# A change to a kernel

A Trainium2 kernel in raw Bass. Each change is traced through the code before it is run; then its result is given, and at the end why.

## The kernel

This version passes the check below. Parts that the changes do not touch are left out, as marked.

~~~python
import concourse.bass as bass
from concourse import mybir
from contextlib import ExitStack
FP32 = mybir.dt.float32
FP32R = mybir.dt.float32r
BF16 = mybir.dt.bfloat16
I32 = mybir.dt.int32
U32 = mybir.dt.uint32
ALU = mybir.AluOpType
ACT = mybir.ActivationFunctionType
AX = mybir.AxisListType
EPS = 1e-5
P = 128
def build(nc, x, adj, nodemask, weight, w_ih, w_hh, b_ih, b_hh, gate_w, gate_b, w1, b1, w2, b2, gamma, beta, out):
    B, N, D = x.shape
    L = weight.shape[0]
    E, _, F = w1.shape
    K = 2
    C = N // P
    FC = F // P
    T = B * N
    S = 2
    G = B // S
    ST = S * L
# ... lines 25 to 31 stand in the diff
    SKIP = 1 << 20
    RING = 4
    LOADS = 8
    dispatched = nc.dram_tensor("dispatched", [E * REGION + P, ROW], FP32, kind="Internal").ap()
    result = nc.dram_tensor("result", [K * T, D], FP32, kind="Internal").ap()
    ctx = ExitStack()
    with ctx:
        def sb(name, shape, dt=FP32):
            return ctx.enter_context(nc.sbuf_tensor(name, shape, dt))
        def sem(name):
            return ctx.enter_context(nc.semaphore(name))
        ident = sb("ident", [P, P])
        lower = sb("lower", [P, P], BF16)
        ones = sb("ones", [P, P], BF16)
# ... lines 46 to 48 left out
        pad = sb("pad", [P, ROW])
# ... lines 50 to 65 left out
        base_e = sb("base_e", [P, E])
        adj_raw = [sb(f"adj_raw{s}", [P, C, N]) for s in range(S)]
        edges_all = sb("edges_all", [P, S * C * N], FP32R)
        edges = [edges_all[:, s * C * N:(s + 1) * C * N].rearrange("p (c n) -> p c n", c=C) for s in range(S)]
        h = [sb(f"h{s}", [P, N]) for s in range(S)]
        halves = sb("halves", [P, S, 4, N], FP32R)
        h_hi, h_lo = ([halves[:, s, i, :] for s in range(S)] for i in (0, 1))
        ht_hi, ht_lo = ([halves[:, s, i, :].rearrange("p (c d) -> p c d", c=C) for s in range(S)] for i in (2, 3))
        agg_hi = sb("agg_hi", [P, N], FP32R)
        agg_lo = sb("agg_lo", [P, N], FP32R)
        r_sb = sb("r_sb", [P, N])
        z_sb = sb("z_sb", [P, N])
        n_sb = sb("n_sb", [P, N])
        t_sb = sb("t_sb", [P, N])
        d_sb = sb("d_sb", [P, N])
# ... lines 81 to 87 left out
        payload = [sb(f"payload{s}", [P, C, K, ROW]) for s in range(S)]
        xfT = sb("xfT", [P, N])
# ... lines 90 to 94 left out
        both = sb("both", [P, C * E], BF16)
# ... lines 96 to 100 left out
        region_e = sb("region_e", [P, E])
        tile_at = sb("tile_at", [P, 2])
        tile_late = sb("tile_late", [P, 2])
        taken = sb("taken", [P, E + 1])
        open_e = sb("open_e", [P, E])
        passed_e = sb("passed_e", [P, E])
        count_i = sb("count_i", [P, E], I32)
        count_f = sb("count_f", [P, E])
        tiles_e = sb("tiles_e", [P, E])
        tile_end = sb("tile_end", [P, E])
        no_more = sb("no_more", [P, E])
        ended = sb("ended", [P, 2, E])
        ended_tiles = sb("ended_tiles", [P, 2, E])
        tile_expert = sb("tile_expert", [P, 2])
        tile_first = sb("tile_first", [P, 2])
        tile_row = sb("tile_row", [P, 2])
        clipped = sb("clipped", [P, 2, 2])
        tile_map = xn[0][0:1, :, :].rearrange("o c d -> o (c d)").bitcast(I32)
        MAP_ROWS = 2 * P
        assert EARLY <= P < TILES <= 2 * P
        pad_rows = sb("pad_rows", [1, E], I32)
        bias_raw = sb("bias_raw", [E, F + D])
        bias_hi = sb("bias_hi", [E, F + D], FP32R)
        bias_lo = bias_raw
        two_rows = sb("two_rows", [P, P], FP32R)
        b1_parts = edges_all
# ... lines 127 to 141 stand in the diff
        weight_raw = [r_sb[:, l * D:(l + 1) * D] for l in range(4)] + [z_sb[:, 0:D]]
        weightT = [n_sb[:, l * D:(l + 1) * D] for l in range(4)] + [z_sb[:, D:2 * D]]
        w_ih_raw = t_sb[:, 0:3 * D].rearrange("p (g e) -> p g e", g=3)
        w_hh_raw = xfT[:, 0:3 * D].rearrange("p (g e) -> p g e", g=3)
        w_ihT = d_sb[:, 0:3 * D]
        raw = [payload[0][:, :, :, :].rearrange("p c k r -> p (c k r)")[:, 0:1024],
               payload[1][:, :, :, :].rearrange("p c k r -> p (c k r)")[:, 0:1024]]
        bank = [ctx.enter_context(nc.psum_tensor(f"bank{i}", [P, 512], FP32)) for i in range(8)]
        ps_agg, ps_r, ps_z, ps_in, ps_hn, ps_t, ps_prep, ps_post = bank
        w2_flat = w2_parts[:, :, :, :].rearrange("p c i d -> p (c i d)")
        fused_bank = [ps_t, ps_in, ps_post, ps_r, ps_z]
        post_bank = [ps_post, ps_prep]
        ps_y = bank[0:RING]
        ps_up, ps_hid, ps_down, ps_xs = bank[0:2], bank[2:4], bank[4:6], bank[6:8]
# ... lines 156 to 190 left out
        mapping, mapped, map_done, map_ready = sem("mapping"), sem("mapped"), sem("map_done"), sem("map_ready")
        padded = sem("padded")
        pool_held = sem("pool_held")
        slot_loaded = [sem(f"slot_loaded{u}") for u in range(SLOTS)]
        xs_t_done, xs_hi_ready, xs_lo_ready, up_done, hid_ready = (sem(n) for n in ("xs_t_done", "xs_hi_ready", "xs_lo_ready", "up_done", "hid_ready"))
        hid_t_done, hid_hi_ready, hid_lo_ready, down_done, res_part, res_ready = (sem(n) for n in ("hid_t_done", "hid_hi_ready", "hid_lo_ready", "down_done", "res_part", "res_ready"))
        res_sent = [sem(f"res_sent{u}") for u in range(SLOTS)]
# ... lines 198 to 209 left out
            (3, "a"): ["logits 0"], (3, "b"): ["chosen 0"],
            (4, "a"): ["places 0"], (4, "b"): ["slots 0"],
            (5, "a"): ["logits 1"], (5, "b"): ["chosen 1"],
            (6, "a"): ["places 1"], (6, "b"): ["slots 1"],
            (7, "a"): ["prep_stats 1"], (7, "b"): ["edges 0"],
            (8, "a"): ["edges 1", "prep_moments 1"], (8, "b"): ["edges 2"],
            (9, "a"): ["x1"], (9, "b"): ["edges 3"]}
        POST_RSTD, PREP_RSTD = {1: 0, 2: 1}, {2: 0, 8: 1}
        POST_NORM, PREP_NORM = {1: 0, 2: 1}, {3: 0, 9: 1}
        POST_T, POST_GATE, POST_COUNT = {2: 0, 3: 1}, {3: 0, 4: 1}, {4: 0, 6: 1}
        POST_COPY, POST_WEIGHT = {2: 0, 3: 1}, {4: 0, 6: 1}
        SEND = {4: (0, 0), 5: (0, 1), 6: (1, 0), 7: (1, 1)}
        assert S == 2 and ST == 10
# ... lines 223 to 228 stand in the diff
                return w1.rearrange("e h f -> h e f")[:, half * 4:half * 4 + 4, :]
            return w2.rearrange("e (c p) d -> p (e c) d", p=P)[:, half * 8:half * 8 + 8, :]
        def before(g, k, first, last):
            if k == 0 and first:
                return None
            return g * ST + (k - 1), (k - 1) % S, (g if k else g - 1), (k - 1) % ST >= ST - S, not (last and k > 0)
        def expert_parts(i):
            half = i % (LOADS // 2)
            if i < LOADS // 2:
                return w1_hi[:, half * 1024:(half + 1) * 1024], w1_lo[:, half * 1024:(half + 1) * 1024]
            return tuple(w2_parts[:, half * 8:half * 8 + 8, part, :] for part in range(2))
        def raw_piece(i):
            return raw[i % 2] if i < LOADS // 2 else raw[i % 2].rearrange("p (a d) -> p a d", d=D)
        def groups(eng, step):
            for k in range(ST):
                step(0, k, True, False)
            with eng.Fori(1, G - 1) as g:
                for k in range(ST):
# ... lines 247 to 265 stand in the diff
                skip_runtime_bounds_check_because="sums of counts from 0 on that the shapes bound, or clipped to these bounds on the chip")
            return loaded
        def tile_values(eng, at, n, most):
            return map_values(eng, tile_map[0:1, bass.ds(at, n)], most)
        def batches(eng, unit):
            first, turns = RING + 1, (B - 3 - (RING + 1)) // RING
            for b in range(-3, first):
                unit(b, b)
            with eng.Fori(0, turns) as i:
                for q in range(RING):
                    unit(i * RING + (first + q), first + q)
            for b in range(first + turns * RING, B + 2):
                unit(b, b)
        @block.sync
        def _(sp):
            x_rows = x.rearrange("b (c p) d -> p (b c) d", p=P)
            sp.dma_start(x1[:, 0:S * C, :], x_rows[:, 0:S * C, :]).then_inc(loaded_x0, 16)
            sp.dma_start(r_sb[:, :].rearrange("p (l e) -> p l e", l=4), weight[0:4, :, :].rearrange("l d e -> d l e")).then_inc(loaded_weights, 16)
# ... lines 284 to 296 left out
            sp.dma_start(dispatched[E * REGION:E * REGION + P, :], pad[:, :]).then_inc(padded, 16)
            for dst, src in ((gate_b_sb, gate_b), (gamma_sb, gamma), (beta_sb, beta)):
                sp.dma_start(dst[:, :], src.rearrange("(a n) -> a n", a=1).to_broadcast([P, src.shape[0]])).then_inc(loaded_consts, 16)
# ... lines 300 to 308 left out
            for part, row in ((bias_hi[:, :].bitcast(FP32), 0), (bias_lo[:, :], 32)):
                for parts, at, width in ((b1_parts, 0, F), (b2_parts, F, D)):
                    sp.dma_start(parts[row:row + 1, :].bitcast(FP32).rearrange("o (e f) -> o e f", e=E), part[:, at:at + width]).then_inc(bias_placed, 16)
            def load_slots(i, reused):
                for u in range(SLOTS):
                    if reused:
                        sp.wait_ge(res_sent[u], i * 2 * 16)
                    for j, row in enumerate(tile_values(sp, i * (2 * SLOTS) + (2 * u + MAP_ROWS), 2, E * REGION)):
                        sp.dma_start(slot[u][:, j, :], dispatched[bass.ds(row, P), :]).then_inc(slot_loaded[u], 16)
            sp.wait_ge(map_ready, 1)
# ... lines 319 to 321 left out
            sp.wait_ge(map_ready, 2)
            for e in range(0, E, 2):
                for row in map_values(sp, pad_rows[0:1, e:e + 2], E * REGION - P):
                    sp.dma_start(dispatched[bass.ds(row, P), :], pad[:, :]).then_inc(padded, 16)
            with sp.Fori(1, EARLY // (2 * SLOTS)) as i:
                load_slots(i, True)
            sp.wait_ge(map_ready, 3)
# ... lines 329 to 331 left out
            with sp.Fori(EARLY // (2 * SLOTS), PAIRS // SLOTS) as i:
# ... lines 333 to 351 left out
        def _(pool):
            pool.memset(ident[:, :], 0.0).then_inc(consts_set, 1)
# ... lines 354 to 357 left out
            pool.affine_select(out=ident[:, :], in_=ident[:, :], compare_op=ALU.not_equal, fill=1.0, base=0,
# ... lines 359 to 363 left out
            pool.iota(base_e[:, :], [[REGION, E]], base=0, channel_multiplier=0, allow_small_or_imprecise_dtypes=True).then_inc(consts_set, 1)
            pool.iota(dest[:, :, :], [[P, B * C], [T, K]], base=0, channel_multiplier=1).then_inc(consts_set, 1)
            pool.iota(region_e[:, :], [[REGION, E]], base=0, channel_multiplier=0, allow_small_or_imprecise_dtypes=True).then_inc(consts_set, 1)
            pool.iota(tile_at[:, :], [[P, 2]], base=0, channel_multiplier=1, allow_small_or_imprecise_dtypes=True).then_inc(consts_set, 1)
            pool.iota(tile_late[:, :], [[P, 2]], base=-EARLY, channel_multiplier=1, allow_small_or_imprecise_dtypes=True).then_inc(consts_set, 1)
            pool.memset(no_more[:, :], 0.0).then_inc(consts_set, 1)
# ... lines 370 to 376 left out
            def rstd_of(i, summed, norm, powered, ready):
# ... lines 378 to 380 left out
                pool.tensor_tensor(norm[:, :, 0], norm[:, :, 0], norm[:, :, 1], ALU.mult).then_inc(ready, 1)
            def low_part(s, i):
                pool.wait_ge(h_hi_ready, i + 1)
                pool.tensor_tensor(h_lo[s], h[s][:, :], h_hi[s].bitcast(FP32), ALU.subtract).then_inc(h_lo_ready, 1)
# ... lines 385 to 388 left out
            def send_rows(g, s, half):
# ... lines 390 to 393 left out
                for c in range(half * C // 2, (half + 1) * C // 2):
                    for k in range(K):
                        pool.indirect_dma_start(
                            out=dispatched[:, :],
                            out_offset=bass.IndirectOffsetOnAxis(ap=slots[s][:, c * K + k:c * K + k + 1], axis=0),
                            in_=payload[s][:, c, k, :], in_offset=None).then_inc(row_sent[s], 16)
            def split_lo(i):
                hi, lo = expert_parts(i)
                pool.wait_ge(expert_hi_ready, i + 1)
                pool.tensor_tensor(lo, raw_piece(i), hi.bitcast(FP32), ALU.subtract).then_inc(experts_split, 1)
            def step(g, k, first, last):
# ... lines 405 to 416 left out
                if first and k == LOADS:
# ... lines 418 to 420 left out
                    pool.tensor_tensor(bias_raw[:, :], bias_raw[:, :], bias_hi[:, :].bitcast(FP32), ALU.subtract).then_inc(bias_split, 1)
# ... lines 422 to 427 left out
                low_part(s, s)
            groups(pool, step)
            pool.wait_ge(z_done, G * ST)
            pool.wait_ge(bias_split, 1)
            pool.memset(b1_parts[:, :].bitcast(FP32), 0.0).then_inc(bias_zeroed, 1)
            sent(G - 1)
            for s in range(S):
                rstd2_of(G - 1, s)
            pool.memset(b2_parts.bitcast(FP32), 0.0).then_inc(bias_zeroed, 1)
            for s in range(S):
                for half in range(2):
                    send_rows(G - 1, s, half)
            def hold(n, static):
# ... lines 441 to 447 stand in the diff
                pool.wait_ge(res_ready, p + 1)
                hold(p, static)
                for j in range(2):
                    pool.indirect_dma_start(
                        out=result[:, :], out_offset=bass.IndirectOffsetOnAxis(ap=slot[u][:, j, D + 1:D + 2].bitcast(U32), axis=0),
                        in_=res[u][:, j, :], in_offset=None, bounds_check=K * T - 1, oob_is_err=False).then_inc(res_sent[u], 16)
            pairs(pool, send_results)
            for u in range(SLOTS):
                pool.wait_ge(res_sent[u], PAIRS // SLOTS * 2 * 16)
            pool.sem_inc(results_in, 1)
            def norms(b, static):
                if 0 <= static < B:
                    rstd_of(b, norm3_ready, norm3[static % RING], power3_ready, rstd3_ready)
                if 0 <= static + 1 < B:
                    q = (static + 1) % RING
                    pool.tensor_tensor(x_beta[q], x1[:, bass.ds((b + 1) * C, C), :], beta_sb[:, None, :].to_broadcast([P, C, D]), ALU.add).then_inc(x_beta_ready, 1)
            batches(pool, norms)
        @block.tensor
        def _(pe):
# ... lines 467 to 474 left out
            pe.transpose(ps_agg[:, 0:nrow], rows[:, :], ident[0:nrow, 0:nrow]).then_inc(w_transposed, 1)
            pe.wait_ge(loaded_weights, 64)
            for i in range(3):
                pe.transpose(ps_in[:, i * D:(i + 1) * D], w_ih_raw[:, i, :], ident[:, :])
                last = pe.transpose(ps_hn[:, i * D:(i + 1) * D], w_hh_raw[:, i, :], ident[:, :])
            for l in range(L):
                last = pe.transpose((ps_r if l < 4 else ps_z)[:, (l % 4) * D:(l % 4 + 1) * D], weight_raw[l], ident[:, :])
# ... lines 482 to 500 left out
            def transpose_h(previous, half):
                st, s = previous[:2]
                pe.wait_ge(h_ready, st * 2 + half + 1)
                for c in range(half * C // 2, (half + 1) * C // 2):
                    last = pe.transpose(ps_t[:, c * P:(c + 1) * P], h[s][:, c * P:(c + 1) * P], ident[:, :])
                if half:
                    last.then_inc(t_done, 1)
            def transpose_prepared(g, s):
                pe.wait_ge(xn_ready, post_index(g, s) + 1)
                for c in range(C):
                    last = pe.transpose(ps_prep[:, c * P:(c + 1) * P], xn[s][:, c, :], ident[:, :])
                last.then_inc(prep_t_done, 1)
            def transpose_post(g, s):
                i = post_index(g, s)
                pe.wait_ge(payload_ready, i + 1)
                for c in range(C):
                    last = pe.transpose(post_bank[s][:, c * P:(c + 1) * P], payload[s][:, c, 0, 0:D], ident[:, :])
                last.then_inc(post_t_done, 1)
            def gate(g, s):
                i = post_index(g, s)
                pe.wait_ge(xfT_ready, i + 1)
                for c in range(C):
                    last = pe.matmul(post_bank[s][:, c * E:(c + 1) * E], lhsT=xfT[:, c * P:(c + 1) * P], rhs=gate_w_sb[:, :], start=True, stop=True)
# ... lines 524 to 533 left out
            def step(g, k, first, last):
# ... lines 535 to 541 left out
                if previous:
# ... lines 543 to 545 left out
                    elif k == 0:
# ... lines 547 to 562 left out
                if not (last and k == ST - 1):
                    if k == ST - 1:
                        pe.wait_ge(edges_ready[0], g + 2)
                    elif k + 1 < S:
# ... lines 567 to 585 left out
            for s in range(S):
                transpose_post(G - 1, s)
                if s:
                    count(G - 1, s - 1)
                gate(G - 1, s)
                if s == 0:
                    pe.wait_ge(mapped, 1)
                    for i in range(2):
                        last = pe.matmul(ps_agg[0:1, i * EARLY:(i + 1) * EARLY], lhsT=clipped[:, i, 0:1], rhs=ident[:, 0:EARLY], start=True, stop=True)
                    last.then_inc(map_done, 1)
            count(G - 1, S - 1)
            pe.wait_ge(map_ready, 2)
            pe.wait_ge(bias_placed, 4 * 16)
            pe.wait_ge(experts_split, LOADS)
            near = {}
            def load_experts(p, static):
                low, high = max(static - 2, 0), min(static + 2, PAIRS)
# ... lines 603 to 614 stand in the diff
                        pe.wait_ge(hid_ready, p - 1)
                    for j in range(2):
                        o = ps_up[q][:, j * F:(j + 1) * F]
                        hi, lo = (xs[q][:, j * P:(j + 1) * P] for xs in (xs_hi, xs_lo))
                        pe.matmul(o, lhsT=two_rows[:, :], rhs=b1_parts[:, bass.ds(e_up[j] * F, F)], start=True, stop=False)
                        pe.matmul(o, lhsT=lo, rhs=w1_hi[:, bass.ds(e_up[j] * F, F)], start=False, stop=False)
                        pe.matmul(o, lhsT=hi, rhs=w1_lo[:, bass.ds(e_up[j] * F, F)], start=False, stop=False)
                        last = pe.matmul(o, lhsT=hi, rhs=w1_hi[:, bass.ds(e_up[j] * F, F)], start=False, stop=True)
                    last.then_inc(up_done, 1)
                if hidden:
                    r = 1 - q
                    pe.wait_ge(hid_ready, p)
                    if static >= 3:
                        pe.wait_ge(hid_lo_ready, p - 2)
                    for j in range(2):
                        for c in range(FC):
                            last = pe.transpose(ps_hid[r][:, (j * FC + c) * P:(j * FC + c + 1) * P], hid[r][:, j, c * P:(c + 1) * P], ident[:, :])
# ... lines 632 to 638 stand in the diff
                        last = pe.transpose(ps_xs[q][:, j * P:(j + 1) * P], slot[u][:, j, 0:D], ident[:, :])
                    last.then_inc(xs_t_done, 1)
                if down:
                    pe.wait_ge(hid_lo_ready, p - 1)
                    if static >= 4:
                        pe.wait_ge(res_ready, p - 3)
                    for j in range(2):
                        o = ps_down[q][:, j * 2 * D:(j + 1) * 2 * D]
                        pe.matmul(o[:, 0:D], lhsT=two_rows[:, :], rhs=b2_parts[:, bass.ds(e_down[j] * D, D)], start=True, stop=False, skip_group_check=True)
                        for c in range(FC):
                            hi, lo = (x[q][:, (j * FC + c) * P:(j * FC + c + 1) * P] for x in (hid_hi, hid_lo))
                            at = e_down[j] * (FC * 2 * D) + c * 2 * D
# ... lines 651 to 665 stand in the diff
                    pe.wait_ge(loaded_y[q], (b - q) * (32 // RING) + 32)
                    if static >= RING:
                        pe.wait_ge(yn_ready, b + 1 - RING)
                    pe.matmul(ps_y[q][:, :], lhsT=ident[:, :], rhs=y0[q], start=True, stop=False)
                    pe.matmul(ps_y[q][:, :], lhsT=ident[:, :], rhs=y1[q], start=False, stop=False)
                    pe.wait_ge(xf_ready, b + 1)
                    pe.matmul(ps_y[q][:, :], lhsT=ident[:, :], rhs=xf[q], start=False, stop=True).then_inc(y_ready, 1)
            batches(pe, add_up)
        @block.scalar
        def _(act):
            def copy(o, i):
                return act.activation(o, i, ACT.Copy)
            act.dma_start(rows[0:3, :], b_ih.rearrange("(g f) -> g f", f=D)).then_inc(loaded_rows, 16)
            act.dma_start(rows[3:6, :], b_hh.rearrange("(g f) -> g f", f=D)).then_inc(loaded_rows, 16)
# ... lines 680 to 697 left out
            def post_norm(g, s):
                i = post_index(g, s)
                act.wait_ge(rstd2_ready, i + 1)
                normalised(lambda c: payload[s][:, c, :, 0:D],
                           lambda c: x1[:, bass.ds(i * C + c, 1), :].to_broadcast([P, K, D]), norm2[s]).then_inc(payload_ready, 1)
            def post_copy(g, s):
                i = post_index(g, s)
                act.wait_ge(post_t_done, i + 1)
                copy(xfT[:, :], post_bank[s][:, :]).then_inc(xfT_ready, 1)
            def gate_weights(g, s):
                i = post_index(g, s)
                act.wait_ge(both_ready, i + 1)
                act.activation(payload[s][:, :, :, D], margin[s][:, :, :], ACT.Sigmoid).then_inc(gate_weight_ready, 1)
            def step(g, k, first, last):
# ... lines 712 to 715 left out
                act.activation(r_sb[:, :], ps_r[:, :], ACT.Sigmoid, bias=bias_rz[:, 0:1]).then_inc(r_ready, 1)
                previous = before(g, k, first, last)
                if previous:
# ... lines 719 to 723 left out
                    elif followed:
# ... lines 725 to 727 left out
                act.activation(z_sb[:, :], ps_z[:, :], ACT.Sigmoid, bias=bias_rz[:, 1:2]).then_inc(z_ready, 1)
                act.wait_ge(pre_n_ready, st + 1)
                for i in range(2):
                    half = slice(i * N // 2, (i + 1) * N // 2)
                    act.activation(n_sb[:, half], t_sb[:, half], ACT.Tanh, bias=cols[:, 2:3]).then_inc(n_ready, 1)
# ... lines 733 to 748 left out
            copy(w_hh_hi[:, :], ps_hn[:, 0:3 * D]).then_inc(w_hi_ready, 1)
            prep_norm(0, 1)
            prepared(0, 0, 0)
            for l in range(L):
                act.wait_ge(w_fused, l + 1)
                copy(w_fused_hi[:, l, :], fused_bank[l][:, 0:3 * D]).then_inc(w_hi_ready, 1)
                if l == 1:
                    prepared(0, 1, 1)
            act.wait_ge(bias_ready, 1)
            split_agg(0)
            groups(act, step)
            for s in range(S):
                post_norm(G - 1, s)
# ... lines 762 to 768 stand in the diff
                    if static >= 2:
                        act.wait_ge(hid_t_done, p - 1)
                    act.activation(hid[q], ps_up[q][:, :].rearrange("p (j f) -> p j f", j=2), ACT.Relu).then_inc(hid_ready, 1)
                if 0 <= static - 1 < PAIRS:
                    r = 1 - q
                    act.wait_ge(hid_t_done, p)
                    if static >= 3:
                        act.wait_ge(down_done, p - 2)
                    copy(hid_hi[r], ps_hid[r][:, :]).then_inc(hid_hi_ready, 1)
                if 0 <= static + 2 < PAIRS:
                    act.wait_ge(xs_t_done, p + 3)
                    copy(xs_hi[q], ps_xs[q][:, 0:2 * P]).then_inc(xs_hi_ready, 1)
            pairs(act, unit)
            def norms(b, static):
                if 0 <= static + 1 < B:
# ... lines 784 to 786 left out
                    for c in range(C):
                        i = (b + 1) * C + c
                        last = act.activation(xf[q][:, c * D:(c + 1) * D], x1[:, bass.ds(i, 1), :], ACT.Identity,
# ... lines 790 to 799 left out
        def _(dve):
# ... lines 801 to 806 left out
            def moments(stat, norm, stat_ready, aggr_ready, ready, i):
# ... lines 808 to 813 left out
                v.tensor_scalar(norm[:, :, 0], norm[:, :, 0], -1.0, None, ALU.mult)
                v.tensor_scalar(norm[:, :, 1], norm[:, :, 1], EPS, None, ALU.add).then_inc(ready, 1)
# ... lines 816 to 826 left out
            def prepared(g, s, i):
                v.wait_ge(ht_hi_ready, i + 1)
                v.tensor_tensor(ht_lo[s], xn[s][:, :, :], ht_hi[s].bitcast(FP32), ALU.subtract).then_inc(ht_lo_ready, 1)
            def split_agg(st):
                v.wait_ge(agg_hi_ready, st + 1)
                v.tensor_tensor(agg_lo[:, :], ps_agg[:, :], agg_hi[:, :].bitcast(FP32), ALU.subtract).then_inc(agg_lo_ready, 1)
            def post_x1(g, s):
                i = post_index(g, s)
                v.wait_ge(t_done, g * ST + ST - S + s + 1)
                for c in range(C):
                    b = i * C + c
                    last = v.scalar_tensor_tensor(x1[:, bass.ds(b, 1), :], ps_t[:, c * P:(c + 1) * P], cols[:, bass.ds(6 + b, 1)],
                                                  x1[:, bass.ds(b, 1), :], ALU.mult, ALU.add)
                last.then_inc(x1_ready, 1)
            def post_dest(g, s):
                i = post_index(g, s)
                v.wait_ge(payload_ready, i + 1)
                v.tensor_copy(payload[s][:, :, :, D + 1].bitcast(I32), dest[:, bass.ds(i * C, C), :])
                v.tensor_copy(norm2_all[:, bass.ds(i * C, C), :], norm2[s][:, :, :])
            def post_gate(g, s, part):
                i = post_index(g, s)
                done = [ROUTE_STARTS[part]]
                def chain(ins, then_max=False):
                    done[0] += 1
                    ins.then_inc(route, 1)
                    v.wait_ge(route, i * ROUTE_STEPS + done[0])
                    if then_max:
                        v.memset(held[:, :], 0.0)
                if part == 0:
                    v.wait_ge(logits_done, i + 1)
                    chain(v.tensor_tensor(logits[:, :, :], post_bank[s][:, 0:C * E].rearrange("p (c e) -> p c e", c=C),
                                          gate_b_sb[:, None, :].to_broadcast([P, C, E]), ALU.add), True)
                    for c in range(C):
                        last = v.max(top[:, c, :], logits[:, c, :])
                    chain(last, True)
                elif part == 1:
                    v.tensor_tensor(margin[s][:, :, 0], top[:, :, 0], top[:, :, 1], ALU.subtract)
                    v.tensor_tensor(margin[s][:, :, 1], top[:, :, 1], top[:, :, 0], ALU.subtract)
                    for c in range(C):
                        last = v.max_index(top_at[:, c, :], top[:, c, :], logits[:, c, :])
                    chain(last)
                    chain(v.tensor_copy(chosen[:, :, :], top_at[:, :, 0:K]))
                    chain(v.tensor_tensor(onehot[:, :, :, :], iota_e[:, None, None, :].to_broadcast([P, C, K, E]),
                                          chosen[:, :, :, None].to_broadcast([P, C, K, E]), ALU.is_equal))
                    v.tensor_tensor(both[:, :].rearrange("p (c e) -> p c e", c=C), onehot[:, :, 0, :], onehot[:, :, 1, :], ALU.add).then_inc(both_ready, 1)
                elif part == 2:
                    v.wait_ge(prefix_done, i + 1)
                    chain(v.tensor_tensor(place[:, :, :], post_bank[s][:, 0:C * E].rearrange("p (c e) -> p c e", c=C),
                                          base_e[:, None, :].to_broadcast([P, C, E]), ALU.add))
                    chain(v.tensor_tensor(base_e[:, :], post_bank[s][:, C * E:(C + 1) * E], base_e[:, :], ALU.add))
                    for k in range(K):
                        last = v.tensor_tensor(picked[:, :, k, :], onehot[:, :, k, :], place[:, :, :], ALU.mult)
                    chain(last, True)
                else:
                    chain(v.tensor_reduce(slots_f[:, :, :], picked[:, :, :, :], AX.X, ALU.add))
                    v.tensor_copy(slots[s][:, :].rearrange("p (c k) -> p c k", c=C), slots_f[:, :, :]).then_inc(slots_ready, 1)
                assert done[0] == (*ROUTE_STARTS[1:], ROUTE_STEPS)[part]
            def extras(g, k, at, first, last):
                for work in VECTOR_WORK.get((k, at), []):
# ... lines 886 to 890 left out
                    elif name == "edges":
# ... lines 892 to 899 left out
                    elif name.startswith("prep"):
                        if not last:
                            (prep_stats if name == "prep_stats" else prep_moments)(g + 1, n)
                    elif not first:
# ... lines 904 to 909 left out
                if last and k == ST - 1 and at == "b":
# ... lines 911 to 913 left out
            def step(g, k, first, last):
                st = g * ST + k
                s = k % S
                halves_of = [slice(i * N // 2, (i + 1) * N // 2) for i in range(2)]
                v.wait_ge(r_ready, st + 1)
                v.scalar_tensor_tensor(t_sb[:, :], ps_hn[:, :], cols[:, 5:6], r_sb[:, :], ALU.add, ALU.mult).then_inc(rh_done, 1)
# ... lines 920 to 924 left out
                if previous:
                    pst, ps, pg, last_layer, followed = previous
                    if not last_layer:
                        v.wait_ge(ht_hi_ready, pst + 3)
                        v.tensor_tensor(ht_lo[ps], ps_t[:, :].rearrange("p (c d) -> p c d", c=C), ht_hi[ps].bitcast(FP32), ALU.subtract).then_inc(ht_lo_ready, 1)
                    elif followed:
# ... lines 931 to 933 left out
                v.tensor_tensor(t_sb[:, :], ps_in[:, :], t_sb[:, :], ALU.add).then_inc(pre_n_ready, 1)
                extras(g, k, "a", first, last)
                for i, half in enumerate(halves_of):
                    v.wait_ge(n_ready, st * 2 + i + 1)
                    v.tensor_tensor(d_sb[:, half], h[s][:, half], n_sb[:, half], ALU.subtract).then_inc(d_ready, 1)
                if not (last and k == ST - 1):
                    split_agg(st + 1)
                for i, half in enumerate(halves_of):
                    v.wait_ge(d_ready, st * 2 + i + 1)
                    v.tensor_tensor(d_sb[:, half], d_sb[:, half], z_sb[:, half], ALU.mult).then_inc(zd_ready, 1)
                for i, half in enumerate(halves_of):
                    v.wait_ge(zd_ready, st * 2 + i + 1)
                    v.tensor_tensor(h[s][:, half], n_sb[:, half], d_sb[:, half], ALU.add).then_inc(h_ready, 1)
# ... lines 947 to 955 left out
            v.tensor_copy(n_sb[:, :], ps_r[:, :]).then_inc(w_copied, 1)
            v.tensor_copy(weightT[4], ps_z[:, 0:D]).then_inc(w_copied, 1)
            v.wait_ge(bias_ready, 1)
            v.tensor_tensor(bias_rz[:, :], cols[:, 0:2], cols[:, 3:5], ALU.add).then_inc(w_copied, 1)
            v.wait_ge(w_hi_ready, 1)
            v.tensor_tensor(w_hh_lo[:, :], ps_hn[:, 0:3 * D], w_hh_hi[:, :].bitcast(FP32), ALU.subtract).then_inc(w_lo_ready, 1)
            v.wait_ge(loaded_adj[0], 16)
            make_edges(0, 0, slice(0, C)).then_inc(edges_ready[0], 1)
            prepared(0, 0, 0)
            for l in range(L):
                v.wait_ge(w_hi_ready, l + 2)
                v.tensor_tensor(w_fused_lo[:, l, :], fused_bank[l][:, 0:3 * D], w_fused_hi[:, l, :].bitcast(FP32), ALU.subtract).then_inc(w_lo_ready, 1)
                if l == 1:
                    prepared(0, 1, 1)
                if l == 2:
                    v.wait_ge(loaded_adj[1], 16)
                    make_edges(0, 1, slice(0, C)).then_inc(edges_ready[1], 1)
            split_agg(0)
            groups(v, step)
# ... lines 975 to 1017 stand in the diff
                if s == 0:
                    v.wait_ge(map_done, 1)
                    v.tensor_copy(tile_map[:, 0:EARLY], ps_agg[0:1, 0:EARLY])
                    v.tensor_copy(tile_map[:, MAP_ROWS:MAP_ROWS + EARLY], ps_agg[0:1, EARLY:2 * EARLY]).then_inc(map_ready, 1)
                for part in range(1, len(PARTS)):
# ... lines 1023 to 1030 stand in the diff
                    v.tensor_tensor(hid_lo[r], ps_hid[r][:, :], hid_hi[r].bitcast(FP32), ALU.subtract).then_inc(hid_lo_ready, 1)
                if 0 <= static + 2 < PAIRS:
                    v.wait_ge(xs_hi_ready, p + 3)
                    v.tensor_tensor(xs_lo[q], ps_xs[q][:, 0:2 * P], xs_hi[q].bitcast(FP32), ALU.subtract).then_inc(xs_lo_ready, 1)
                if 0 <= static - 2 < PAIRS:
                    u = (static - 2) % SLOTS
                    v.wait_ge(down_done, p - 1)
                    down = ps_down[q][:, :].rearrange("p (j i d) -> p j i d", j=2, i=2)
                    for j in range(2):
                        v.tensor_scalar(res[u][:, j, :], down[:, j, 0, :], slot[u][:, j, D:D + 1], None, ALU.mult).then_inc(res_part, 1)
                    for j in range(2):
# ... lines 1042 to 1048 stand in the diff
                if before:
                    v.wait_ge(yn_ready, b - 1)
                    v.tensor_tensor(final[r], final[r], gamma_sb[:, None, :].to_broadcast([P, C, D]), ALU.mult).then_inc(scaled_ready, 1)
                if now:
                    v.wait_ge(y_ready, b + 1)
                    v.memset(held[:, :], 0.0)
                    for c in range(C):
                        last = v.bn_stats(stat2[:, c, :], ps_y[q][:, c * D:(c + 1) * D])
                    last.then_inc(y_stats, 1)
                    v.wait_ge(y_stats, b + 1)
                    v.memset(held[:, :], 0.0)
                    for c in range(C):
                        last = v.bn_aggr(norm3[q][:, c, :], stat2[:, c, :])
                    last.then_inc(y_aggr, 1)
                if before:
                    v.wait_ge(scaled_ready, b - 1)
                    v.wait_ge(x_beta_ready, b - 1)
                    v.tensor_tensor(final[r], final[r], x_beta[r], ALU.add).then_inc(final_ready, 1)
                if now:
                    v.wait_ge(y_aggr, b + 1)
                    v.tensor_scalar(norm3[q][:, :, 0], norm3[q][:, :, 0], -1.0, None, ALU.mult)
                    v.tensor_scalar(norm3[q][:, :, 1], norm3[q][:, :, 1], EPS, None, ALU.add).then_inc(norm3_ready, 1)
# ... lines 1071 to 1088 left out
~~~

## The check

Each version is built for the chip and then run in the instruction-level simulator with its race detector on. The run must end, and the outputs must be finite and agree with the reference within bounds. A version can fail by a data race, a semaphore race, a deadlock, NaN or inf, wrong values, a read of memory that it has not written, or a refusal by the build. The simulator fills memory that was never written with NaN and refuses most reads of bytes that still belong to an earlier tile. The race detector takes semaphore waits and drains, with what follows from them, as order. Queue order serves between TensorE's matmuls and transposes, except in the row-tile case below; on another engine it does not order a compute instruction's write after an earlier compute instruction's read, whatever the distance. It also counts as data races, when nothing orders them, two engines on one PSUM bank and 32-partition quadrant, reads included; two matmuls from different row tiles of one tiling mode into one bank and quadrant; and two Pool instructions in which different Q7 cores both read or both write the same 16 partitions, the cores being counted from each operand's start partition. A wait on an engine's compute instruction covers its earlier compute instructions. Most reads of SBUF or PSUM bytes last written under another tensor's name are refused, padding included.

## Change 1, to the kernel above

~~~diff
--- before.py
+++ after.py
@@ -25,7 +25,7 @@
     ROW = D + 2
     REGION = T + P
     TILES = (K * T + E * (P - 1)) // P
-    SLOTS = 8
+    SLOTS = 12
     TILES += -TILES % (2 * SLOTS)
     PAIRS = TILES // 2
     EARLY = (K * (B - S) * N - E * (P - 1)) // P // (2 * SLOTS) * (2 * SLOTS)
@@ -127,15 +127,16 @@
         b2_parts = halves[:, 0, :, :].rearrange("p i n -> p (i n)")
         assert E * F == S * C * N and E * D == 4 * N
         room = [adj_raw[q][:, 1:4, :].rearrange("p c n -> p (c n)") for q in range(2)]
-        out_room = [r_sb, z_sb, n_sb, t_sb]
-        slot = [room[u % 2][:, u // 2 * 2 * ROW:(u // 2 + 1) * 2 * ROW].rearrange("p (j r) -> p j r", j=2) for u in range(SLOTS)]
+        out_room = [r_sb, z_sb, n_sb, t_sb, xfT, d_sb]
+        slot = [room[u % 2][:, u // 2 * 2 * ROW:(u // 2 + 1) * 2 * ROW].rearrange("p (j r) -> p j r", j=2) for u in range(SLOTS - 2)]
+        slot += [h[q][:, 0:2 * ROW].rearrange("p (j r) -> p j r", j=2) for q in range(2)]
         res = [out_room[u // 2][:, u % 2 * 2 * D:(u % 2 + 1) * 2 * D].rearrange("p (j d) -> p j d", j=2) for u in range(SLOTS)]
         hid = [adj_raw[q][:, 0, :].rearrange("p (j f) -> p j f", j=2) for q in range(2)]
         xs_hi, xs_lo = ([halves[:, 1, i, q * 2 * P:(q + 1) * 2 * P] for q in range(2)] for i in (0, 1))
         hid_hi = [halves[:, 1, 2, :], agg_hi[:, :]]
         hid_lo = [halves[:, 1, 3, :], agg_lo[:, :]]
         y0, y1 = ([edges_all[:, (k * 4 + q) * N:(k * 4 + q + 1) * N].bitcast(FP32) for q in range(RING)] for k in range(K))
-        xf = [h[0][:, :], h[1][:, :], xfT[:, :], d_sb[:, :]]
+        xf = [payload[q][:, :, :, :].rearrange("p c k r -> p (c k r)")[:, i * N:(i + 1) * N] for q in range(2) for i in range(2)]
         x_beta = [adj_raw[0][:, q, :].rearrange("p (c d) -> p c d", c=C) for q in range(RING)]
         final = [adj_raw[1][:, q, :].rearrange("p (c d) -> p c d", c=C) for q in range(RING)]
         norm3 = [sb(f"norm3{q}", [P, C, 2]) for q in range(RING)]
@@ -223,6 +224,8 @@
         CONSTS = 16
         ROUTE_STARTS = (0, 2, 5, 8)
         ROUTE_STEPS = 9
+        LATE_MAP = 8
+        assert LATE_MAP % 2 == 0 and LATE_MAP + 2 < SLOTS
         def w_piece(i):
             half = i % (LOADS // 2)
             if i < LOADS // 2:
@@ -247,19 +250,14 @@
                     step(g, k, False, False)
             for k in range(ST):
                 step(G - 1, k, False, True)
-        def pairs(eng, unit, late_map=None):
+        def pairs(eng, unit):
             for p in range(-2, SLOTS):
-                unit(p, p)
-            if late_map:
-                late_map()
+                unit(p, p, 0)
             with eng.Fori(1, PAIRS // SLOTS - 1) as i:
                 for u in range(SLOTS):
-                    unit(i * SLOTS + u, SLOTS + u)
+                    unit(i * SLOTS + u, SLOTS + u, i)
             for p in range(PAIRS - SLOTS, PAIRS + 2):
-                unit(p, p)
-        def loads_until(p, static):
-            u = static % SLOTS
-            return (p - u) * (2 * 16 // SLOTS) + 2 * 16
+                unit(p, p, PAIRS // SLOTS - 1)
         def map_values(eng, values, most):
             _, loaded = nc.values_load_multi_w_load_instructions(
                 values, engines=[eng.engine], min_val=0, max_val=most, bass_reorder=False,
@@ -441,7 +439,7 @@
                 if static:
                     pool.wait_ge(pool_held, n)
                 pool.tensor_tensor(held_pool[:, :], exponent[:, 0:1], exponent[:, 0:1], ALU.add).then_inc(pool_held, 1)
-            def send_results(p, static):
+            def send_results(p, static, turn):
                 if not 0 <= static < PAIRS:
                     return
                 u = static % SLOTS
@@ -603,12 +601,20 @@
                 values = tile_values(pe, p * 2 + 2 * (low - static), 2 * (high - low), E - 1)
                 near.clear()
                 near.update({low + n: values[2 * n:2 * n + 2] for n in range(high - low)})
-            def unit(p, static):
+            def unit(p, static, turn):
                 q = static % 2
                 up, hidden, down, rows_in = (0 <= static + ahead < PAIRS for ahead in (0, -1, -2, 2))
                 if static >= 0 and static % 2 == 0:
                     load_experts(p, static)
                 e_up, e_down = near.get(static), near.get(static - 2)
+                if static == LATE_MAP + 1:
+                    pe.wait_ge(xs_lo_ready, static + 1)
+                    pe.wait_ge(mapped, 2)
+                    for i in range(2):
+                        at = 2 * P + i * (TILES - EARLY)
+                        pe.matmul(bank[7][0:1, at:at + P - EARLY], lhsT=clipped[:, i, 0:1], rhs=ident[:, EARLY:P], start=True, stop=True)
+                        last = pe.matmul(bank[7][0:1, at + P - EARLY:at + TILES - EARLY], lhsT=clipped[:, i, 1:2], rhs=ident[:, 0:TILES - P], start=True, stop=True)
+                    last.then_inc(map_done, 1)
                 if up:
                     pe.wait_ge(xs_lo_ready, p + 1)
                     if static >= 2:
@@ -632,7 +638,11 @@
                     last.then_inc(hid_t_done, 1)
                 if rows_in:
                     u = (static + 2) % SLOTS
-                    pe.wait_ge(slot_loaded[u], loads_until(p + 2, static + 2))
+                    if static == LATE_MAP + 1:
+                        pe.wait_ge(map_ready, 3)
+                    if static >= 0:
+                        turn += (static % SLOTS + 2) // SLOTS
+                    pe.wait_ge(slot_loaded[u], turn * (2 * 16) + 2 * 16)
                     if static >= 0:
                         pe.wait_ge(xs_lo_ready, p + 1)
                     for j in range(2):
@@ -651,15 +661,7 @@
                             last = pe.matmul(o, lhsT=hi, rhs=w2_flat[:, bass.ds(at, 2 * D)], start=False, stop=(c == FC - 1), skip_group_check=True)
                             last = pe.matmul(o[:, 0:D], lhsT=lo, rhs=w2_flat[:, bass.ds(at, D)], start=False, stop=(c == FC - 1), skip_group_check=True)
                     last.then_inc(down_done, 1)
-            def late_map():
-                pe.wait_ge(mapped, 2)
-                for i in range(2):
-                    at = 2 * P + i * (TILES - EARLY)
-                    pe.matmul(bank[7][0:1, at:at + P - EARLY], lhsT=clipped[:, i, 0:1], rhs=ident[:, EARLY:P], start=True, stop=True)
-                    last = pe.matmul(bank[7][0:1, at + P - EARLY:at + TILES - EARLY], lhsT=clipped[:, i, 1:2], rhs=ident[:, 0:TILES - P], start=True, stop=True)
-                last.then_inc(map_done, 1)
-                pe.wait_ge(map_ready, 3)
-            pairs(pe, unit, late_map)
+            pairs(pe, unit)
             def add_up(b, static):
                 if 0 <= static < B:
                     q = static % RING
@@ -762,7 +764,7 @@
                 post_copy(G - 1, s)
             for s in range(S):
                 gate_weights(G - 1, s)
-            def unit(p, static):
+            def unit(p, static, turn):
                 q = static % 2
                 if 0 <= static < PAIRS:
                     act.wait_ge(up_done, p + 1)
@@ -975,43 +977,44 @@
             post_x1(G - 1, S - 1)
             post_stats(G - 1, S - 1)
             post_moments(G - 1, S - 1)
+            MAP_PARTS = 4
             steps = [0]
             def chain(ins):
                 steps[0] += 1
                 ins.then_inc(mapping, 1)
                 v.wait_ge(mapping, steps[0])
-            def map_tiles(late):
+            def map_tiles(late, part):
                 at = tile_late if late else tile_at
-                chain(v.tensor_tensor(count_f[:, :], base_e[:, :], region_e[:, :], ALU.subtract))
-                chain(v.tensor_scalar(count_i[:, :], count_f[:, :], float(P - 1 if late else 0), None, ALU.add))
-                chain(v.tensor_scalar(count_i[:, :], count_i[:, :], 7, None, ALU.arith_shift_right))
-                chain(v.tensor_copy(tiles_e[:, :], count_i[:, :]))
-                v.tensor_tensor(passed_e[:, :], tiles_e[:, :], taken[:, 1:E + 1], ALU.subtract)
-                chain(v.tensor_tensor(open_e[:, :], tiles_e[:, :], taken[:, 0:E], ALU.subtract))
-                chain(v.tensor_tensor_scan(tile_end[:, :], open_e[:, :], no_more[:, :], 0.0, ALU.add, ALU.add))
-                chain(v.tensor_tensor(ended[:, :, :], tile_end[:, None, :].to_broadcast([P, 2, E]), at[:, :, None].to_broadcast([P, 2, E]), ALU.is_le))
-                v.tensor_reduce(tile_expert[:, :], ended[:, :, :], AX.X, ALU.add)
-                chain(v.tensor_tensor(ended_tiles[:, :, :], ended[:, :, :], passed_e[:, None, :].to_broadcast([P, 2, E]), ALU.mult))
-                chain(v.tensor_reduce(tile_first[:, :], ended_tiles[:, :, :], AX.X, ALU.add))
-                chain(v.tensor_tensor(tile_first[:, :], at[:, :], tile_first[:, :], ALU.subtract))
-                chain(v.tensor_tensor(tile_first[:, :], tile_first[:, :], taken[:, 0:1].to_broadcast([P, 2]), ALU.add))
-                chain(v.tensor_scalar(tile_first[:, :], tile_first[:, :], float(P), None, ALU.mult))
-                chain(v.scalar_tensor_tensor(tile_row[:, :], tile_expert[:, :], float(REGION), tile_first[:, :], ALU.mult, ALU.add))
-                v.tensor_scalar(clipped[:, 1, :], tile_row[:, :], float(E * REGION), None, ALU.min)
-                v.tensor_scalar(clipped[:, 0, :], tile_expert[:, :], float(E - 1), None, ALU.min).then_inc(mapped, 1)
-                if not late:
-                    chain(v.tensor_tensor(count_f[:, :], tiles_e[:, :], tile_end[:, :], ALU.subtract))
-                    chain(v.tensor_scalar(count_f[:, :], count_f[:, :], float(EARLY), None, ALU.add))
-                    chain(v.tensor_scalar(count_f[:, :], count_f[:, :], 0.0, None, ALU.max))
-                    chain(v.tensor_tensor(taken[:, 0:E], count_f[:, :], tiles_e[:, :], ALU.min))
-            def late_map():
-                map_tiles(True)
-                v.wait_ge(map_done, 2)
-                new = TILES - EARLY
-                v.tensor_copy(tile_map[:, EARLY:TILES], bank[7][0:1, 2 * P:2 * P + new])
-                v.tensor_copy(tile_map[:, MAP_ROWS + EARLY:MAP_ROWS + TILES], bank[7][0:1, 2 * P + new:2 * P + 2 * new]).then_inc(map_ready, 1)
+                if part == 0:
+                    chain(v.tensor_tensor(count_f[:, :], base_e[:, :], region_e[:, :], ALU.subtract))
+                    chain(v.tensor_scalar(count_i[:, :], count_f[:, :], float(P - 1 if late else 0), None, ALU.add))
+                    chain(v.tensor_scalar(count_i[:, :], count_i[:, :], 7, None, ALU.arith_shift_right))
+                    chain(v.tensor_copy(tiles_e[:, :], count_i[:, :]))
+                elif part == 1:
+                    v.tensor_tensor(passed_e[:, :], tiles_e[:, :], taken[:, 1:E + 1], ALU.subtract)
+                    chain(v.tensor_tensor(open_e[:, :], tiles_e[:, :], taken[:, 0:E], ALU.subtract))
+                    chain(v.tensor_tensor_scan(tile_end[:, :], open_e[:, :], no_more[:, :], 0.0, ALU.add, ALU.add))
+                    chain(v.tensor_tensor(ended[:, :, :], tile_end[:, None, :].to_broadcast([P, 2, E]), at[:, :, None].to_broadcast([P, 2, E]), ALU.is_le))
+                elif part == 2:
+                    v.tensor_reduce(tile_expert[:, :], ended[:, :, :], AX.X, ALU.add)
+                    chain(v.tensor_tensor(ended_tiles[:, :, :], ended[:, :, :], passed_e[:, None, :].to_broadcast([P, 2, E]), ALU.mult))
+                    chain(v.tensor_reduce(tile_first[:, :], ended_tiles[:, :, :], AX.X, ALU.add))
+                    chain(v.tensor_tensor(tile_first[:, :], at[:, :], tile_first[:, :], ALU.subtract))
+                    chain(v.tensor_tensor(tile_first[:, :], tile_first[:, :], taken[:, 0:1].to_broadcast([P, 2]), ALU.add))
+                else:
+                    chain(v.tensor_scalar(tile_first[:, :], tile_first[:, :], float(P), None, ALU.mult))
+                    chain(v.scalar_tensor_tensor(tile_row[:, :], tile_expert[:, :], float(REGION), tile_first[:, :], ALU.mult, ALU.add))
+                    v.tensor_scalar(clipped[:, 1, :], tile_row[:, :], float(E * REGION), None, ALU.min)
+                    v.tensor_scalar(clipped[:, 0, :], tile_expert[:, :], float(E - 1), None, ALU.min).then_inc(mapped, 1)
+            def take_early():
+                chain(v.tensor_tensor(count_f[:, :], tiles_e[:, :], tile_end[:, :], ALU.subtract))
+                chain(v.tensor_scalar(count_f[:, :], count_f[:, :], float(EARLY), None, ALU.add))
+                chain(v.tensor_scalar(count_f[:, :], count_f[:, :], 0.0, None, ALU.max))
+                chain(v.tensor_tensor(taken[:, 0:E], count_f[:, :], tiles_e[:, :], ALU.min))
             chain(v.memset(taken[:, :], 0.0))
-            map_tiles(False)
+            for part in range(MAP_PARTS):
+                map_tiles(False, part)
+            take_early()
             for s in range(S):
                 post_dest(G - 1, s)
                 post_gate(G - 1, s, 0)
@@ -1023,8 +1026,15 @@
                     post_gate(G - 1, s, part)
             v.wait_ge(slots_ready, B)
             v.tensor_copy(pad_rows[:, :], base_e[0:1, :]).then_inc(map_ready, 1)
-            def unit(p, static):
+            def unit(p, static, turn):
                 q = static % 2
+                if 0 <= LATE_MAP - static <= MAP_PARTS and static != LATE_MAP:
+                    map_tiles(True, MAP_PARTS - (LATE_MAP - static))
+                if static == LATE_MAP + 1:
+                    v.wait_ge(map_done, 2)
+                    new = TILES - EARLY
+                    v.tensor_copy(tile_map[:, EARLY:TILES], bank[7][0:1, 2 * P:2 * P + new])
+                    v.tensor_copy(tile_map[:, MAP_ROWS + EARLY:MAP_ROWS + TILES], bank[7][0:1, 2 * P + new:2 * P + 2 * new]).then_inc(map_ready, 1)
                 if 0 <= static - 1 < PAIRS:
                     r = 1 - q
                     v.wait_ge(hid_hi_ready, p)
@@ -1042,7 +1052,7 @@
                         v.wait_ge(res_part, (p - 2) * 2 + j + 1)
                         last = v.scalar_tensor_tensor(res[u][:, j, :], down[:, j, 1, :], slot[u][:, j, D:D + 1], res[u][:, j, :], ALU.mult, ALU.add)
                     last.then_inc(res_ready, 1)
-            pairs(v, unit, late_map)
+            pairs(v, unit)
             def finish(b, static):
                 now, before = 0 <= static < B, 0 <= static - 2 < B
                 q, r = static % RING, (static - 2) % RING
~~~

### Trace

1. The diff, in order.
 - `SLOTS` goes from 8 to 12, which touches `TILES`, `PAIRS`, `EARLY`, `slot_loaded` and `res_sent`.
 - `out_room` gains `xfT` and `d_sb`. Slots 10 and 11 go on `h[0]`, `h[1]`. `xf` moves to `payload`.
 - `LATE_MAP = 8` with an assert.
 - `pairs` passes a `turn`, and the separate late map call and `loads_until` go away.
 - Pool and ACT units take `turn`.
 - PE issues the late map matmuls in unit 9 into bank 7 and waits `map_ready` 3 there.
 - DVE splits `map_tiles` into four parts, run in units 4 to 7, with the copies in unit 9.

2. Shapes. `E * D == 4 * N` and `E * F == S * C * N` fit D=128, N=512, C=4, E=16, F=256, ROW=130. B is not printed. With B=16, `TILES` is (16384+2032)//128 = 143, rounded up to a multiple of 24: 144. `EARLY` is 96, a multiple of 24. `PAIRS` is 72, so there are 6 turns, 4 of them early. The assertion 96 <= 128 < 144 <= 256 holds, and 8+2 < 12 holds.

3. Buffer extents. Slots 0 to 9 use `u // 2` up to 4, hence 5*260 = 1300 of the 1536 floats in each `room`. `h[q][:, 0:260]` fits 512. `res` u=11 is `out_room[5]` columns 256:512. `payload` holds 4*2*130 = 1040 floats, and `xf` uses 1024. No SBUF is added except through names that already exist. Eight semaphores are added; the total lies in lines left out.

4. Can the first DMA into `h[1]` overtake an `h` access? SP issues the first slots after `sp.wait_ge(map_ready, 1)`. That increment follows DVE's `post_x1(G - 1, S - 1)`, which waits for the last `t_done`. PE gives `t_done` after transposing `h`, having waited `h_ready`. DVE's own read of `h` is closed by its `d_ready` wait, and Pool's `low_part` read by `h_lo_ready` into PE's matmuls. Ordered.

5. `res` on `xfT` and `d_sb`. DVE writes `res[8]` in unit 10 after `v.wait_ge(down_done, p - 1)`. PE's gate matmuls on `xfT` precede every `down_done`, and ACT's copy into `xfT` precedes those gates through `xfT_ready`. The last `d_sb` reads are the `h` adds, which increment `h_ready`; this reaches DVE again through `t_done`. Nothing else keeps data there, because `xf` left both.

6. Reuse of `res[u]`. DVE does not wait `res_sent` itself. SP waits `res_sent[u]` at `i * 2 * 16` before reloading the same slot u; the load leads to `slot_loaded[u]`, PE's transpose, `down_done`, and then DVE. For pair 12: SP i=1 waits 32, which is both results of pair 0. The chain still pairs `slot[u]` with `res[u]`, so it closes for all twelve.

7. `xf` on `payload`. Could ACT overwrite a row still being sent by Pool's indirect DMA? ACT reaches `norms` after its last unit that waits `xs_t_done` 72. That needs PE's wait on the last slots, loaded by SP after the last group's rows are in `dispatched`. SP's `row_sent` waits are in left-out lines (319 to 321, 329 to 331); the loads of those rows need them for correctness whatever the change does. ACT writes all four 128-column pieces of each `xf` before `xf_ready`, so PE reads only written bytes. FP32 operands are unchanged in kind.

8. `slot_loaded` thresholds. Static -2 and -1: u=0, 1, turn 0, wait 32. Static 9: (9+2)//12=0, u=11, wait 32. Static 10: (12)//12=1, u=0, wait 64, pair 12. Loop i=3, u=10: turn 4, wait 160 for pair 48, whose turn is 48//12=4. Tail static 60: turn 5, u=2, wait 192, pair 62. Static 70 loads no rows. All agree with two DMAs of 16 per turn, and SP cannot issue the next pair in a slot before its results are sent.

9. Parity and indices. 12 is even, so `static % 2` matches p in loop and tail (60 is a multiple of 12). Statics 4 to 9 occur only in the prefix: loop statics are 12 to 23, tail ones from 60. Each map part therefore runs once, and `steps` counts straight through.

10. DVE map parts. Static 4, 5, 6, 7 give part 0, 1, 2, 3. Each part ends in a `chain` wait except part 3, which ends with `mapped`. The unchained `passed_e` and `tile_expert` writes are covered by the next chain's wait on a later DVE instruction. `take_early` reads `tiles_e` and `tile_end` before late part 0 rewrites them, with chains between. Rewriting `clipped` needs PE's early read finished: DVE has waited `map_done` 1.

11. Bank 7. `ps_xs[1]` is bank 7, holding pair 9 after PE unit 7. PE unit 9 waits `xs_lo_ready` 10, which DVE gives in its unit 7 after ACT's `xs_hi_ready` 10. Both readers are then out. The matmuls write columns 256 to 352 on partition 0. DVE reads them after `map_done` 2; PE writes pair 11 into bank 7 only after `map_ready` 3, in the same unit. ACT's read of bank 7 needs pair 11's `xs_t_done`. The Trainium skill's PSUM page says collisions count by bank and quadrant, reads included; none is left open here. The `start=True` bits clearing hurts nothing, since it clears bits, not data, and nothing accumulates onto the pair 9 transposes.

12. Does unit 9 deadlock? DVE unit 9 needs its unit 8: `hid_hi_ready` 8, `xs_hi_ready` 11, `down_done` 7. PE unit 8 gives the transposes for pair 10 and the down of pair 6 (count 7); ACT unit 8 needs `up_done` 9 and `hid_t_done` 8, also PE unit 8. PE's map matmuls stand before anything in unit 9 that awaits DVE unit 9. `mapped` 2 comes from DVE unit 7. No cycle.

13. `tile_map` users. DVE writes columns 96:144 and 352:400. PE reads expert values for pairs 48 and above far after unit 9; SP waits `map_ready` 3 after i=3, whose last tiles are 95. Early readers touch columns below 96 or from 256 to 351. Disjoint or ordered.

14. Longer unrolled bodies may hold more index registers; the printed lines show no limit reached. The riskiest new access is ACT writing `xf` into `payload` over Pool's sends, closed by `act.wait_ge(xs_t_done, p + 3)` behind the last loads. The forecast is a pass, with the remaining doubt in unseen waits and in builder resources.

Verdict before the run: it passes the check (chance of passing: 82 in 100).

### Result

The version passed the check.

## Why change 1 passed

A near version failed with a data race:

~~~text
PsumBankConflict: PSUM bank conflict (core 0): PE WRITE(bank7) and the earlier Activation READ(bank7) both use PSUM bank 7, partitions 0-31, and nothing orders them: the earlier instruction is Activation instruction #778 and engine PE is only synchronized with Activation instructions through #777.
Prior Instruction I-8006 : ACT Activation wait:S[xs_t_done]>=10 out=[dt.float32r@halves_set+2304:[[4096, 128], [1, 256]]] in=[dt.float32@bank7_set:[[512, 128], [1, 256]], 0, 1, 0] func=ActivationFunctionType.Copy  update:S[xs_hi_ready]++1
[cut]
~~~

From that version to this one:

~~~diff
--- before.py
+++ after.py
@@ -226,4 +226,5 @@
         ROUTE_STEPS = 9
         LATE_MAP = 8
+        assert LATE_MAP % 2 == 0 and LATE_MAP + 2 < SLOTS
         def w_piece(i):
             half = i % (LOADS // 2)
@@ -608,4 +609,5 @@
                 e_up, e_down = near.get(static), near.get(static - 2)
                 if static == LATE_MAP + 1:
+                    pe.wait_ge(xs_lo_ready, static + 1)
                     pe.wait_ge(mapped, 2)
                     for i in range(2):
~~~

PE reuses bank 7 in unit 9: `ps_xs[1]` is `bank[7]`, filled with pair 9's transposes in unit 7, and the late map matmuls write other columns of that bank, from column 256 on, which still counts as the same bank. The line that keeps this right is `pe.wait_ge(xs_lo_ready, static + 1)`, a wait for 10. DVE gives the tenth increment in its unit 7 after `v.wait_ge(xs_hi_ready, p + 3)`, so both readers of pair 9 are out.

The near version lacks that wait. Its message names ACT's copy waiting `xs_t_done` 10, with output at offset 2304, which is `xs_hi[1]`, against a PE write of bank 7. PE had then only waited `xs_lo_ready` 9 in unit 8. `mapped` 2 does not help, because DVE runs the last map part before its unit 7 `xs_hi_ready` wait. PE's unit 8 wait on `hid_lo_ready` 7 reaches only ACT's preceding `hid_hi` copy, which likely is #777.

The kernel before the change ran `late_map` after unit 7 on both engines, so `mapped` 2 followed DVE's wait for `xs_hi_ready` 10. The rule that two engines on one bank and quadrant need order, reads included, is in the message and the Trainium skill's PSUM page. The near diff's new assert emits no instruction; with `LATE_MAP` at 8 it holds.

The trace in hindsight. The forecast was right. Step 11 decided it: it found pair 9 in bank 7 and closed it with `xs_lo_ready` 10.

Step 10 is false in "before late part 0 rewrites them": late part 0 rewrites `tiles_e`, while `tile_end` is rewritten in part 1. The order still holds.

Step 14 called the `payload` write "The riskiest new access"; the near version's run puts the thin spot at bank 7, where one wait decides.

Step 2 rested on a guessed B of 16, and step 7 on left-out `row_sent` waits. The pass settles the doubts about unseen waits and builder resources for this simulated build only; a chip run is not run.

To carry over. When a block that writes a shared PSUM bank moves inside a software-pipelined loop, recount which wait covers the bank's last readers on every engine. A semaphore such as `mapped` that covered them at the old place may be raised before those reads at the new one.
